# A change to a kernel

A Trainium2 kernel in raw Bass. Each change is traced through the code before it is run; then its result is given, and at the end why.

## The inputs

From the reference program:

~~~python
kernel_name = 'mk_flamingo_gated_d1_seqx_r8_4ef6cb'
~~~

The reference program's inputs, by name, type and shape:

~~~text
x: float32 [32, 128, 128]
ctx_1024: float32 [32, 120, 128]
mask_Bx1x1xS2_ik0: int32 [32, 1, 1, 120]
g_xattn: float32 [1]
g_ffn: float32 [1]
L0_xattn_Wq: float32 [128, 128]
L0_xattn_bq: float32 [128]
L0_xattn_Wk: float32 [128, 128]
L0_xattn_bk: float32 [128]
L0_xattn_Wv: float32 [128, 128]
L0_xattn_bv: float32 [128]
L0_ffn_w_up: float32 [512, 128]
L0_ffn_w_down: float32 [128, 512]
~~~

## The kernel

This version passes the check below. Parts that the changes do not touch are left out, as marked.

~~~python
from contextlib import ExitStack
import concourse.bass as bass
from concourse import mybir
F32 = mybir.dt.float32
F32R = mybir.dt.float32r
BF16 = mybir.dt.bfloat16
I32 = mybir.dt.int32
ALU = mybir.AluOpType
ACT = mybir.ActivationFunctionType
AX = mybir.AxisListType
B, S, D = 32, 128, 128
KV = 120
H, HD = 16, 8
F = 512
NB = 4
QUADS = B // NB
R = 4
# ... lines 18 to 24 stand in the diff
VC = 32
MASKED_SCORE = -1e30
MASKED_EXP = -1e38
def flamingo_kernel(nc, x, context, mask, g_xattn, g_ffn, wq, bq, wk, bk, wv, bv, w_up, w_down, out):
    ctx = ExitStack()
    with ctx:
        def sb(name, shape, dt=F32):
            return ctx.enter_context(nc.sbuf_tensor(name, shape, dt))
        def psum(name, shape):
            return ctx.enter_context(nc.psum_tensor(name, shape, F32))
        def sem(name):
            return ctx.enter_context(nc.semaphore(name))
        xs = sb("xs", [S, B + 1, D])
        ident = sb("ident", [128, 128])
        ident_b = sb("ident_b", [128, 128], BF16)
        ident_d = sb("ident_d", [128, 128])
        ones = sb("ones", [128, 128])
        w_raw = sb("w_raw", [128, 3, D])
        w_t = sb("w_t", [128, 3, D])
        qk_bias_raw = sb("qk_bias_raw", [128, 2])
        qk_bias = sb("qk_bias", [128, 2])
        v_bias = sb("v_bias", [128, D])
        gates = sb("gates", [128, 2])
        tanh_g = sb("tanh_g", [128, 2])
        gated_bias = sb("gated_bias", [128, D])
        mask_rows = sb("mask_rows", [B, KV], I32)
        mask_rows_f = sb("mask_rows_f", [B, KV])
        exp_bias = sb("exp_bias", [KV, B])
        exp_bias_quad = [sb(f"exp_bias_quad{p}", [KV, NB]) for p in range(2)]
        mask_all = sb("mask_all", [QUADS, NB * KV], I32)
        masked = sb("masked", [QUADS, NB * KV])
        masked_rows = sb("masked_rows", [2, QUADS, NB * KV])
        minus_half = sb("minus_half", [128, B + 1])
        half = sb("half", [128, B + 1])
        context_in = sb("context_in", [KV, 2, NB, D])
# ... lines 60 to 63 left out
        xn = sb("xn", [S, NB, D])
        xn_t = sb("xn_t", [D, NB * S])
        context_t = sb("context_t", [D, NB, KV])
        q_all = sb("q_all", [128, NB * S])
        k_all = [sb(f"k_all{p}", [128, NB * KV]) for p in range(2)]
        q_pairs = [sb(f"q_pairs{p}", [128, PAIRS, NB * S], F32R) for p in range(2)]
        q_diag = [sb(f"q_diag{p}", [128, R, NB * S]) for p in range(2)]
        k_rows = [sb(f"k_rows{p}", [128, PAIRS * R * NB * KV], F32R) for p in range(2)]
        k_pairs = [k.rearrange("p (u n c) -> p u n c", u=PAIRS, n=R) for k in (k_rows[0][:], k_rows[1][:])]
# ... lines 73 to 80 left out
        att = sb("att", [S, D])
        stats2 = sb("stats2", [S, B + 1, 2, 3])
        mean2 = sb("mean2", [S, B + 1])
        mean_gap = sb("mean_gap", [S, B + 1])
        var2 = sb("var2", [S, B + 1])
        root = sb("root", [S, B + 1])
        var2_eps = sb("var2_eps", [S, B + 1])
        root_eps = sb("root_eps", [S, B + 1])
        ffn_den = sb("ffn_den", [S, B + 1])
        ffn_scale = sb("ffn_scale", [S, B + 1])
        wu_raw = sb("wu_raw", [128, FC, D])
        wd_raw = sb("wd_raw", [D, F])
        tern = sb("tern", [128, 2, F])
        tern_neg = sb("tern_neg", [128, 2, F])
        abs_sum = sb("abs_sum", [128, 2])
# ... lines 96 to 112 stand in the diff
        rms_inv = sb("rms_inv", [S, NB])
        rms_eps = sb("rms_eps", [S, NB])
        eps = sb("eps", [S, NB])
        ps_k = psum("ps_k", [128, R * 512])
        ps_q = psum("ps_q", [128, PAIRS * 512])
# ... lines 118 to 125 stand in the diff
        ld_w = sem("ld_w")
        ld_masks = sem("ld_masks")
        ld_mask_all = sem("ld_mask_all")
        ld_gates = sem("ld_gates")
        ld_qk_bias = sem("ld_qk_bias")
        ld_v_bias = sem("ld_v_bias")
# ... lines 132 to 159 left out
        xb_ok = sem("xb_ok")
# ... lines 161 to 169 left out
        v_ok = sem("v_ok")
# ... lines 171 to 174 left out
        max_ok = sem("max_ok")
# ... lines 176 to 183 left out
        o_ok = sem("o_ok")
        t_ps = sem("t_ps")
# ... lines 186 to 193 left out
        scale2_ok = sem("scale2_ok")
        abs_ok = sem("abs_ok")
        abs_ps = sem("abs_ps")
        thresh_ok = sem("thresh_ok")
        neg_ok = sem("neg_ok")
        tern_ok = sem("tern_ok")
        ternt_ps = sem("ternt_ps")
        ternt_ok = sem("ternt_ok")
        y_ok = sem("y_ok")
# ... lines 203 to 212 stand in the diff
        sqsum_ok = sem("sqsum_ok")
        down_ps = sem("down_ps")
        ssq_ps = sem("ssq_ps")
        meansq_ok = sem("meansq_ok")
        rms_ok = sem("rms_ok")
        rmse_ok = sem("rmse_ok")
        pairs_ok = sem("pairs_ok")
        rinv_ok = sem("rinv_ok")
# ... lines 221 to 227 stand in the diff
        early_query = (1, 2)
        first_tasks = ((CT, 0, k_bank[0]), (XT, 0, ps_p[:]), (KP, 0, k_bank[1]), (QP, 0, k_bank[3]),
                       (VP, 0, k_bank[2]), (CT, 1, k_bank[0]), (XT, 1, k_bank[1]), (KP, 1, ps_p[:]))
        def by_dimension(ap):
            return ap.rearrange("p (r n i) -> p r i n", r=R, n=R)
        SEGMENTS = (slice(0, B + 1 - 2 * NB), slice(B + 1 - 2 * NB, B + 1 - NB), slice(B + 1 - NB, B + 1))
        block = ctx.enter_context(nc.Block())
        def quads(eng, step):
            with eng.Fori(0, QUADS // 2 - 1) as it:
                for par in range(2):
                    step(it, par, 2)
            step(QUADS // 2 - 1, 0, 1)
            step(QUADS // 2 - 1, 1, 0)
        def quads_deep(eng, step):
            with eng.Fori(0, QUADS // 2 - 2) as it:
                for par in range(2):
                    step(it, par, 4)
            for last in range(4):
                step(QUADS // 2 - 2 + last // 2, last % 2, 3 - last)
        def spread_pairs(eng, par):
            for u in range(PAIRS):
# ... lines 249 to 254 left out
        def _(sp):
            def load_x(q, loaded):
                sp.dma_start(xs[:, bass.ds(q * NB + 1, NB), :], x[bass.ds(q * NB, NB)].rearrange("b s d -> s b d")) \
# ... lines 258 to 263 left out
            for n, b in enumerate((bq, bk)):
# ... lines 265 to 267 left out
            for n, g in enumerate((g_xattn, g_ffn)):
# ... lines 269 to 273 left out
            sp.dma_start(v_bias[:], bv.rearrange("(o n) -> o n", o=1).to_broadcast([128, D])).then_inc(ld_v_bias, 16)
# ... lines 275 to 279 left out
            def spread_mask(q, par):
                sp.dma_start(k_pairs[par][1::64].bitcast(F32).rearrange("p u n c -> p (u n) c"),
                             masked_rows[:, bass.ds(q, 1), :].to_broadcast([2, PAIRS * R, NB * KV])) \
# ... lines 283 to 319 left out
            quads_deep(sp, step)
            with sp.Fori(0, QUADS - 1) as q:
                sp.wait_ge(res_ok, RES0 + NB * (q + 1))
                sp.dma_start(out[bass.ds(q * NB, NB)].rearrange("b s d -> s b d"),
                             xs[:, bass.ds(q * NB + 1, NB), :]).then_inc(st_out, 16)
            for b in (B - NB, B - NB // 2):
                sp.wait_ge(res_ok, RES0 + b + NB // 2)
                sp.dma_start(out[b:b + NB // 2].rearrange("b s d -> s b d"), xs[:, b + 1:b + 1 + NB // 2, :]) \
                    .then_inc(st_out, 16)
            sp.wait_ge(st_out, 16 * (QUADS + 1))
        @block.gpsimd
        def _(pool):
            pool.memset(ident[:], 0.0).then_inc(ident_zero, 1)
            pool.wait_ge(ident_zero, 1)
            pool.affine_select(out=ident[:], in_=ident[:], compare_op=ALU.not_equal, fill=1.0, base=0,
                               pattern=[[-1, 128]], channel_multiplier=1).then_inc(ident_ok, 1)
            pool.memset(k_rows[0][:].bitcast(F32), 0.0).then_inc(pad_ok[0], 1)
# ... lines 337 to 342 left out
            def add_bias(q):
                pool.wait_ge(xn_ok, NB * (q + 1))
                pool.tensor_tensor(xs[:, bass.ds(q * NB + 1, NB), :], xs[:, bass.ds(q * NB + 1, NB), :],
                                   gated_bias[:].rearrange("p (o n) -> p o n", o=1).to_broadcast([S, NB, D]),
                                   ALU.add).then_inc(xb_ok, 1)
# ... lines 348 to 354 left out
            pool.memset(ones[:], 1.0).then_inc(ones_ok, 1)
# ... lines 356 to 361 left out
            pool.memset(k_rows[1][:].bitcast(F32), 0.0).then_inc(pad_ok[1], 1)
# ... lines 363 to 378 left out
            def step(k, par, ahead):
                q = 2 * k + par
                if ahead:
                    pool.wait_ge(exp_ok, PAIRS * NB * q + EXP0)
                    exp_biases(q + 1, 1 - par)
                if ahead < 2:
                    roots(1 - ahead)
                if ahead >= 3:
# ... lines 387 to 409 stand in the diff
                act.dma_start(w_raw[:, n, :], w).then_inc(ld_w, 16)
            act.wait_ge(ident_ok, 1)
            act.activation(ident_d[:].rearrange("p (r i n) -> p r i n", r=R, n=R), by_dimension(ident[:]), ACT.Copy) \
                .then_inc(ident_d_ok, 1)
            act.activation(ident_b[:], ident[:], ACT.Copy).then_inc(ident_b_ok, 1)
            act.activation(v_blocks[0][:].rearrange("p b h c -> p (b h c)"),
                           ident[0:KV, 0:1].to_broadcast([KV, NB * H * VC]), ACT.Copy, scale=0.0).then_inc(vzero_ok, 1)
            for n, done in ((1, 1), (0, 2)):
                act.wait_ge(wt_ps, done)
                act.activation(w_t[:, n, :].rearrange("p (r i n) -> p r i n", r=R, n=R),
                               by_dimension(k_bank[n][:, 0:D]), ACT.Copy).then_inc(wt_ok, 1)
            act.wait_ge(ld_gates, 32)
            act.activation(tanh_g[:], gates[:], ACT.Tanh).then_inc(tanh_ok, 1)
            act.wait_ge(wt_ps, 3)
            act.wait_ge(tanh_ok, 1)
            act.activation(w_t[:, 2, :], k_bank[2][:, 0:D], ACT.Copy, scale=tanh_g[:, 0:1]).then_inc(wt_ok, 1)
            act.wait_ge(bias_ps, 1)
            act.activation(qk_bias[:], k_bank[3][:, 0:2], ACT.Copy).then_inc(bias_ok, 1)
            def evacuate(task, q, par, bank):
                if task == XT:
                    act.wait_ge(xt_ps, q + 1)
                    act.activation(xn_t[:], bank, ACT.Copy).then_inc(xt_ok, 1)
                elif task == CT:
                    act.wait_ge(ct_ps, q + 1)
                    act.activation(context_t[:].rearrange("p b k -> p (b k)"), bank[:, 0:NB * KV], ACT.Copy) \
                        .then_inc(ct_ok, 1)
                elif task == QP:
                    act.wait_ge(q_ps, q + 1)
                    act.activation(q_all[:], bank, ACT.Identity, bias=qk_bias[:, 0:1]).then_inc(q_ok, 1)
                elif task == KP:
                    act.wait_ge(k_ps, q + 1)
                    act.activation(k_all[par][:], bank[:, 0:NB * KV], ACT.Identity, bias=qk_bias[:, 1:2]) \
                        .then_inc(k_ok, 1)
                else:
                    act.wait_ge(vzero_ok, 1 + par)
                    act.wait_ge(v_ps, q + 1)
                    act.activation(bass.AP(v_blocks[par], 0, [[NB * H * VC, KV], [2 * VC, NB * H // 2],
                                                              [VC + HD, 2], [1, HD]]),
                                   bank[0:KV].rearrange("p (m a i) -> p m a i", a=2, i=HD), ACT.Copy) \
                        .then_inc(v_ok, 1)
            act.wait_ge(bias_ok, 1)
            for task, q, bank in first_tasks:
                evacuate(task, q, q, bank)
                if (task, q) == (QP, 0):
                    act.wait_ge(pad_ok[0], 3)
                    act.wait_ge(q_ok, 1)
                    spread_pairs(act, 0)
                    spread_diag(act, 0)
            act.wait_ge(diag_ok[0], 16 * R)
# ... lines 459 to 467 stand in the diff
            def maxima_to_rows():
                act.activation(max_rows[:], turned_max, ACT.Copy).then_inc(maxrows_ok, 1)
            act.wait_ge(maxt_ps, 1)
            maxima_to_rows()
            def step(k, par, ahead):
                q = 2 * k + par
                for b in range(NB):
# ... lines 475 to 480 left out
                    for u in range(PAIRS):
                        act.activation(probs[b % 2][:, 2 * u:2 * u + 2].rearrange("p r n s -> p (r n s)"),
                                       ps_k[0:KV, u * 1024:(u + 1) * 1024], ACT.Exp,
                                       bias=exp_bias_quad[par][:, b:b + 1], scale=SCALE).then_inc(exp_ok, 1)
                        if u == 0 and more and late == 0:
                            evacuate(XT, q + 2, par, ps_p[:])
                    if more and late == 1:
                        act.wait_ge(diag_ok[1 - par], 16 * R * (k + par + 1))
# ... lines 489 to 499 stand in the diff
                    if more and late == 0:
# ... lines 501 to 509 stand in the diff
                for c in range(FC):
                    act.wait_ge(up_ps, FC * q + c + 1)
                    act.activation(act_h[par][:, c, :], k_bank[c], ACT.Gelu).then_inc(gelu_ok, 1)
            def square(q, par):
                act.wait_ge(sqsum_ok, SUM0 + q)
                for c in range(FC):
# ... lines 516 to 533 stand in the diff
            def warm_up(n):
                for _ in range(n):
                    pe.matmul(ps_p[:, 0:128], ident[:], ident[:], start=True, stop=True)
            pe.wait_ge(ident_ok, 1)
            warm_up(10)
            pe.wait_ge(ld_w, 48)
            for n in (1, 0, 2):
                pe.transpose(k_bank[n][:, 0:D], w_raw[:, n, :], ident[:]).then_inc(wt_ps, 1)
            pe.wait_ge(ld_qk_bias, 32)
            pe.wait_ge(ident_d_ok, 1)
            pe.matmul(k_bank[3][:, 0:2], ident_d[:], qk_bias_raw[:], start=True, stop=True).then_inc(bias_ps, 1)
            def prepare(task, q, k, par, bank):
                if task == XT:
                    pe.wait_ge(xn_ok, NB * (q + 1))
                    for b in range(NB):
                        mm = pe.transpose(bank[:, b * S:(b + 1) * S], xn[:, b, :], ident[:])
                    mm.then_inc(xt_ps, 1)
                elif task == CT:
                    pe.wait_ge(ld_ctx[par], 16 * (k + 1))
                    for b in range(NB):
                        mm = pe.transpose(bank[:, b * KV:(b + 1) * KV], context_in[:, par, b, :], ident[0:KV, 0:KV])
                    mm.then_inc(ct_ps, 1)
                elif task == QP:
                    pe.wait_ge(xt_ok, q + 1)
                    pe.matmul(bank, w_t[:, 0, :], xn_t[:], start=True, stop=True).then_inc(q_ps, 1)
                elif task == KP:
                    pe.wait_ge(ct_ok, q + 1)
                    pe.matmul(bank[:, 0:NB * KV], w_t[:, 1, :], context_t[:].rearrange("p b k -> p (b k)"),
                              start=True, stop=True).then_inc(k_ps, 1)
                else:
                    pe.wait_ge(ct_ok, q + 1)
                    for b in range(NB):
                        mm = pe.matmul(bank[0:KV, b * D:(b + 1) * D], context_t[:, b, :], w_t[:, 2, :],
                                       start=True, stop=True)
                    mm.then_inc(v_ps, 1)
            def by_query(b, par, u):
                for s in range(2):
                    rows = slice(64 * s, 64 * s + 64)
                    mm = pe.matmul(ps_q[:, s * 512:s * 512 + R * KV], q_pairs[par][rows, u, b * S:(b + 1) * S],
                                   k_pairs[par][rows, u, :, b * KV:(b + 1) * KV], start=True, stop=True)
                mm.then_inc(s_ps, 1)
            def by_key(b, par):
                for r in range(R):
                    rows = slice(32 * r, 32 * r + 32)
                    pe.matmul(k_bank[r][0:KV], k_all[par][rows, b * KV:(b + 1) * KV],
                              q_diag[par][rows, :, b * S:(b + 1) * S], start=True, stop=False)
            def turn_maxima(b):
                for r in range(R):
                    mm = pe.matmul(turned_max[32 * r:32 * r + 32], neg_max[b % 2][:, r, :], ident_b[:], start=True, stop=True)
                return mm
            def shift():
                for n in range(R):
                    for r in range(R):
                        rows = slice(32 * r, 32 * r + R)
                        mm = pe.matmul(k_bank[r][0:KV, n * S:(n + 1) * S], row_of[rows, n, :], max_rows[rows, :],
                                       start=False, stop=(n == R - 1))
                mm.then_inc(st_ps, 1)
            def products(b, par, u):
                for a in range(2):
                    for j in range(J):
                        h = 8 * u + 2 * j + a
                        mm = pe.matmul(ps_o[32 * j:32 * j + 32, u * S:(u + 1) * S], v_blocks[par][:, b, h, :],
                                       probs[b % 2][:, h // R, h % R, :], start=(a == 0), stop=(a == 1))
                return mm
            def turn_back(t):
                pe.wait_ge(o_ok, t + 1)
                for n in range(2):
                    mm = pe.transpose(ps_o[:, n * S:(n + 1) * S], att_t[:, n, :], ident[:])
                mm.then_inc(t_ps, 1)
            pe.wait_ge(wt_ok, 3)
            pe.wait_ge(bias_ok, 1)
            for task, q, bank in first_tasks:
                if (task, q) == (CT, 1):
                    pe.wait_ge(v_ok, 1)
                prepare(task, q, 0, q, bank)
                if (task, q) == (KP, 0):
                    pe.wait_ge(maskf_ok, 1)
                    pe.transpose(ps_o[0:KV, 0:B], mask_rows_f[:], ident[0:B, 0:B]).then_inc(maskt_ps, 1)
            pe.wait_ge(k_ok, 2)
            warm_up(12)
            def first_of_quad(npar, times):
                pe.wait_ge(first_ok[npar], 16 * (R + 1 + PAIRS) * times)
# ... lines 616 to 622 left out
            prepare(QP, 1, 0, 1, ps_p[:])
            rest_of_quad(0, 1)
            pe.wait_ge(max_ok, 1)
# ... lines 626 to 630 left out
            pe.wait_ge(max_ok, 2)
# ... lines 632 to 637 left out
            prepare(VP, 1, 0, 1, ps_p[:])
            pe.wait_ge(max_ok, 3)
            by_query(1, 0, 1)
            pe.wait_ge(max_ok, 4)
            pe.wait_ge(ones_ok, 1)
            for n in range(2):
                pe.matmul(ps_o[:, n * S:(n + 1) * S], ones[:], ones[:], start=True, stop=True)
            turn_maxima(1).then_inc(o_ps, O0)
# ... lines 646 to 651 stand in the diff
                    mm = pe.transpose(ps_p[:, b * S:(b + 1) * S], y[:, b, :], ident[:])
                mm.then_inc(yt_ps, 1)
            def next_task(task, q, k, par):
                if task == XT:
                    pe.wait_ge(v_ok, q)
# ... lines 657 to 664 left out
                prepare(task, q, k, par, ps_p[:])
            def step(k, par, ahead):
                q = 2 * k + par
                for b in range(NB):
# ... lines 669 to 671 left out
                    pe.wait_ge(exp_ok, EXP0 + PAIRS * (t + 1))
# ... lines 673 to 676 left out
                        pe.wait_ge(maxrows_ok, t + 2)
                        shift()
                    if more[2]:
                        pe.wait_ge(max_ok, PAIRS * (t + 3))
                    if more[3] and b in early_query:
# ... lines 682 to 702 stand in the diff
                        by_query((b + 3) % NB, pars[3], 0)
                    pe.wait_ge(att_ok, t + 1)
                    if b == 0:
                        pe.wait_ge(v_ok, q + 1)
                    for u in range(PAIRS):
                        mm = products(b, par, u)
                    if more[2]:
                        mm = turn_maxima(b + 2)
                    mm.then_inc(o_ps, 1)
                    if b in after_products and ahead >= 2:
                        next_task(after_products[b], q + 2, k + 1, par)
                    if more[3]:
                        if b == 1:
# ... lines 716 to 777 stand in the diff
            def measure_x(q, loaded, times, batches):
                dve.wait_ge(loaded, 16 * times)
                for b in batches:
                    dve.bn_stats(stats[:, b, :], xs[:, q * NB + b + 1, :]).then_inc(stats_ok, 1)
            def moments_of_x(q):
# ... lines 783 to 785 left out
                dve.tensor_scalar(var_eps[:], moments[:, :, 1], LN_EPS, None, ALU.add).then_inc(vareps_ok, 1)
            def normalise(q, batches):
                dve.wait_ge(rstd_ok, q + 1)
                dve.wait_ge(xt_ps, q)
                for b in batches:
                    dve.tensor_scalar(xn[:, b, :], xs[:, q * NB + b + 1, :], moments[:, b, 0:1],
                                      rstd[:, b:b + 1], ALU.subtract, ALU.mult).then_inc(xn_ok, 1)
            def maximum(t, b, u):
                dve.wait_ge(s_ps, PAIRS * t + u + 1)
                dve.tensor_reduce(neg_max[b % 2][:, 2 * u:2 * u + 2, 0:R],
                                  ps_q[:].rearrange("p (r c) -> p r c", r=2)[:, :, 0:R * KV]
                                  .rearrange("p r (n k) -> p r n k", n=R),
                                  AX.X, ALU.max, negate=True).then_inc(max_ok, 1)
            turned = ps_o[:, 0:2 * S].rearrange("p (m c) -> p m c", c=VC)
            def finish(t):
                dve.wait_ge(t_ps, t + 1)
# ... lines 802 to 804 left out
                dve.tensor_tensor(att[:].rearrange("p (m a i) -> p m a i", a=2, i=HD),
                                  turned[:, :, 0:2 * HD].rearrange("p m (a i) -> p m a i", a=2),
                                  inv_den[:].rearrange("p (m a o) -> p m a o", a=2, o=1).to_broadcast([S, H // 2, 2, HD]),
                                  ALU.mult).then_inc(att_ok, 1)
            def residual(t):
                dve.wait_ge(att_ok, t + 1)
                dve.tensor_tensor(xs[:, t, :], xs[:, t, :], att[:], ALU.add).then_inc(x2_ok, 1)
            def measure(t):
                dve.wait_ge(x2_ok, X20 + t + 1)
                dve.bn_stats(stats2[:, t], xs[:, t, :]).then_inc(stats2_ok, 1)
# ... lines 815 to 824 left out
            dve.tensor_scalar(masked[:], mask_all[:], 0.0, MASKED_SCORE, ALU.is_equal, ALU.mult).then_inc(masked_ok, 1)
# ... lines 826 to 828 left out
            for b in range(NB):
                dve.tensor_scalar(xn[:, b, :], xs[:, b + 1, :], moments[:, b, 0:1],
                                  rstd[:, b:b + 1], ALU.subtract, ALU.mult).then_inc(xn_ok, 1)
            dve.wait_ge(maskt_ps, 1)
            dve.tensor_scalar(exp_bias[:], ps_o[0:KV, 0:B], 0.0, MASKED_EXP, ALU.is_equal, ALU.mult).then_inc(expb_ok, 1)
            dve.wait_ge(tanh_ok, 1)
            dve.wait_ge(ld_v_bias, 16)
            dve.tensor_scalar(gated_bias[:], v_bias[:], tanh_g[:, 0:1], None, ALU.mult).then_inc(gbias_ok, 1)
# ... lines 837 to 839 left out
            dve.tensor_reduce(row_sum[:], ident[:].rearrange("p (r c) -> p c r", r=R)[:, 0:R], AX.X, ALU.add) \
# ... lines 841 to 845 left out
            dve.memset(mean_gap[:], 0.0).then_inc(gelu_ok, GELU0)
            dve.memset(xs[:, 0, :], 0.0).then_inc(x2_ok, X20)
# ... lines 848 to 852 left out
            maximum(1, 1, 0)
            moments_of_x(2)
            maximum(1, 1, 1)
            maximum(2, 2, 0)
            normalise(2, range(NB))
# ... lines 858 to 873 stand in the diff
            def ternary_weights(n):
                dve.wait_ge(neg_ok, n + 1)
                dve.scalar_tensor_tensor(out=tern[:, n, :], in0=raws[n], scalar=thresh[:, n:n + 1],
                                         in1=tern_neg[:, n, :], op0=ALU.is_gt, op1=ALU.subtract) \
                    .then_inc(tern_ok, 1)
            def moments_of(n):
                cols = SEGMENTS[n]
                dve.wait_ge(stats2_ok, cols.stop)
                even, odd = stats2[:, cols, 0], stats2[:, cols, 1]
                dve.tensor_tensor(mean2[:, cols], even[:, :, 1], odd[:, :, 1], ALU.add).then_inc(moments2_ok, 1)
                dve.tensor_tensor(mean_gap[:, cols], even[:, :, 1], odd[:, :, 1], ALU.subtract).then_inc(moments2_ok, 1)
                dve.tensor_tensor(var2[:, cols], even[:, :, 2], odd[:, :, 2], ALU.add).then_inc(moments2_ok, 1)
                dve.wait_ge(moments2_ok, 5 * n + 3)
                dve.tensor_scalar(mean2[:, cols], mean2[:, cols], 0.5, None, ALU.mult).then_inc(gap_ok, 1)
                dve.scalar_tensor_tensor(out=mean_gap[:, cols], in0=mean_gap[:, cols], scalar=0.25,
                                         in1=mean_gap[:, cols], op0=ALU.mult, op1=ALU.mult).then_inc(gap_ok, 1)
                dve.wait_ge(gap_ok, 2 * n + 2)
                dve.scalar_tensor_tensor(out=var2[:, cols], in0=var2[:, cols], scalar=1.0 / D, in1=mean_gap[:, cols],
                                         op0=ALU.mult, op1=ALU.add).then_inc(moments2_ok, 1)
                dve.wait_ge(moments2_ok, 5 * n + 4)
                dve.tensor_scalar(var2_eps[:, cols], var2[:, cols], LN_EPS, None, ALU.add).then_inc(moments2_ok, 1)
            def scales_of(n):
                cols = SEGMENTS[n]
                dve.wait_ge(root_ok, 2 * n + 2)
                dve.scalar_tensor_tensor(out=ffn_den[:, cols], in0=root_eps[:, cols], scalar=RMS_EPS,
                                         in1=root[:, cols], op0=ALU.mult, op1=ALU.add).then_inc(den2_ok, 1)
                dve.wait_ge(den2_ok, n + 1)
                dve.reciprocal(ffn_scale[:, cols], ffn_den[:, cols]).then_inc(scale2_ok, 1)
            def norm(q):
                for b in range(NB):
# ... lines 904 to 923 stand in the diff
                        measure_x(q + 3, ld_x_late[1 - par], k + par + 1, (0, 1))
                    if ahead >= 3 and b == 3:
                        normalise(q + 3, (2, 3))
                    if ahead >= 3 and b == 1:
                        dve.wait_ge(stats_ok, NB * (q + 4))
                    if ahead or b < 1:
                        maximum(t + 3, b + 3, 1)
                    measure(t)
                    if ahead >= 3 and b == 0:
                        measure_x(q + 3, ld_x_late[1 - par], k + par + 1, (2, 3))
                    if ahead >= 3 and b == 1:
# ... lines 935 to 969 stand in the diff
                    dve.tensor_tensor(pair_sum[:, n, :], squares[:, 2 * n, :], squares[:, 2 * n + 1, :], ALU.add) \
                        .then_inc(pairs_ok, 1)
# ... lines 972 to 1018 stand in the diff
def kernel(**inputs):
    import numpy as np
    import concourse.bacc as bacc
    from concourse.bass_utils import run_bass_kernel_spmd
    nc = bacc.Bacc("TRN2", target_bir_lowering=False, num_devices=1)
    arrays, args = {}, []
    for name in _INS:
        a = np.ascontiguousarray(inputs[name])
        if name.startswith("mask"):
            a = a.reshape(B, KV)
        arrays[f"in_{name}"] = a
        args.append(nc.dram_tensor(f"in_{name}", a.shape, mybir.dt.from_np(a.dtype), kind="ExternalInput").ap())
    out = nc.dram_tensor("out_0", (B, S, D), F32, kind="ExternalOutput").ap()
# ... lines 1032 to 1034 left out
~~~

## The check

Each version is built for the chip and then run in the instruction-level simulator with its race detector on. The run must end, and the outputs must be finite and agree with the reference within bounds. A version can fail by a data race, a semaphore race, a deadlock, NaN or inf, wrong values, a read of memory that it has not written, or a refusal by the build. The simulator fills memory that was never written with NaN and refuses most reads of bytes that still belong to an earlier tile.

## Change 1, to the kernel above

~~~diff
--- before.py
+++ after.py
@@ -18,7 +18,6 @@
 PAIRS = 2
 J = 4
 FC = F // 128
-FS = 3
 LN_EPS = 1e-5
 RMS_EPS = 1e-8
 SCALE = float(HD) ** -0.5
@@ -96,17 +95,14 @@
         thresh = sb("thresh", [128, 2])
         neg_thresh = sb("neg_thresh", [128, 2])
         wu_t = sb("wu_t", [D, F], F32R)
-        wd_t = sb("wd_t", [128, FC, D], F32R)
+        wd_t = sb("wd_t", [128, FC, D])
         y = sb("y", [S, NB, D])
-        y_hi = sb("y_hi", [128, NB * S], F32R)
-        y_lo = sb("y_lo", [128, NB * S], F32R)
+        y_hi = [sb(f"y_hi{p}", [128, NB * S], F32R) for p in range(2)]
+        y_lo = [sb(f"y_lo{p}", [128, NB * S], F32R) for p in range(2)]
         act_h = [sb(f"act_h{p}", [128, FC, NB * S]) for p in range(2)]
         squares = sb("squares", [128, FC, NB * S])
-        h_hi, h_lo = ([k[:, n * FS * NB * S:(n + 1) * FS * NB * S].rearrange("p (c t) -> p c t", c=FS)
-                       for k in (k_rows[0][:], k_rows[1][:])] for n in range(2))
-        ffn_t = sb("ffn_t", [D, NB * S])
         square_sum = sb("square_sum", [128, 2, NB * S])
-        pair_sum = sb("pair_sum", [128, 2, NB * S])
+        pair_sum = tern_neg
         gelu_warm = sb("gelu_warm", [128, 1])
         mean_sq = sb("mean_sq", [S, NB])
         rms = sb("rms", [S, NB])
@@ -118,8 +114,7 @@
         ps_o = psum("ps_o", [128, 512])
         ps_p = psum("ps_p", [128, 512])
         k_bank = [ps_k[:, r * 512:(r + 1) * 512] for r in range(R)]
-        down_bank = ps_q[:, 0:512]
-        back_bank = ps_q[:, 512:1024]
+        abs_total = ps_o[:, 3 * S:3 * S + 2]
         turned_max = ps_o[:, 2 * S:3 * S]
         ld_x = [sem(f"ld_x{p}") for p in range(2)]
         ld_x_late = [sem(f"ld_x_late{p}") for p in range(2)]
@@ -203,10 +198,6 @@
         yt_ps = sem("yt_ps")
         yhi_ok = sem("yhi_ok")
         ylo_ok = sem("ylo_ok")
-        hhi_ok = sem("hhi_ok")
-        hlo_ok = sem("hlo_ok")
-        ft_ok = sem("ft_ok")
-        back_ps = sem("back_ps")
         up_ps = sem("up_ps")
         gelu_ok = sem("gelu_ok")
         sq_ok = sem("sq_ok")
@@ -221,7 +212,7 @@
         res_ok = sem("res_ok")
         st_out = sem("st_out")
         EXP0, O0, X20 = 1, 1, 1
-        GELU0, SUM0, MEANSQ0, FT0, RES0 = FC, 1, 1, 1, 1
+        GELU0, SUM0, MEANSQ0, RES0 = FC, 1, 1, NB
         XT, CT, QP, KP, VP = "x", "context", "Q", "K", "V"
         before_products = {0: XT, 1: QP, 2: KP}
         after_products = {0: CT, 3: VP}
@@ -387,23 +378,14 @@
                     deviations(q + 3)
                     add_bias(q + 3)
             quads_deep(pool, step)
-            def low_parts(q, par):
-                for c in range(FS):
-                    pool.wait_ge(hhi_ok, FS * q + c + 1)
-                    pool.tensor_tensor(h_lo[par][:, c, :], act_h[par][:, c, :], h_hi[par][:, c, :].bitcast(F32),
-                                       ALU.subtract).then_inc(hlo_ok, 1)
-            low_parts(0, 0)
             roots(2)
-            low_parts(1, 1)
             def stage(k, par, ahead):
                 q = 2 * k + par
                 pool.wait_ge(meansq_ok, MEANSQ0 + q + 1)
                 pool.tensor_tensor(rms[:], mean_sq[:], half[:, 0:NB], ALU.pow).then_inc(rms_ok, 1)
                 pool.wait_ge(rms_ok, q + 1)
                 pool.tensor_tensor(rms_eps[:], rms[:], eps[:], ALU.add).then_inc(rmse_ok, 1)
-                if ahead >= 2:
-                    low_parts(q + 2, par)
-            quads_deep(pool, stage)
+            quads(pool, stage)
         @block.scalar
         def _(act):
             for n, w in ((1, wk), (0, wq), (2, wv)):
@@ -459,9 +441,9 @@
             act.wait_ge(first_ok[0], 16 * (R + 1 + PAIRS))
             evacuate(QP, 1, 1, ps_p[:])
             act.activation(gelu_warm[:], tanh_g[:, 0:1], ACT.Exp).then_inc(exp_ok, EXP0)
-            def high_part(q):
+            def high_part(q, par):
                 act.wait_ge(yt_ps, q + 1)
-                act.activation(y_hi[:], ps_p[:], ACT.Copy).then_inc(yhi_ok, 1)
+                act.activation(y_hi[par][:], ps_p[:], ACT.Copy).then_inc(yhi_ok, 1)
             def out_of_bank(t):
                 act.wait_ge(o_ps, O0 + t)
                 act.activation(att_t[:].rearrange("p a s -> p (a s)"), ps_o[:, 0:2 * S], ACT.Copy).then_inc(o_ok, 1)
@@ -489,11 +471,17 @@
                         evacuate(QP, q + 2, par, ps_p[:])
                     if more and late == 2:
                         evacuate(KP, q + 2, par, ps_p[:])
+                    if ahead == 0 and b == 0:
+                        act.wait_ge(ternt_ps, 1)
+                        act.activation(wu_t[:], ps_p[:], ACT.Copy).then_inc(ternt_ok, 1)
+                    if ahead == 0 and b == 1:
+                        act.wait_ge(ternt_ps, 2)
+                        act.activation(wd_t[:].rearrange("p c d -> p (c d)"), ps_p[:], ACT.Copy, scale=tanh_g[:, 1:2]) \
+                            .then_inc(ternt_ok, 1)
+                    if ahead == 0 and b > 1:
+                        high_part(b - 2, b - 2)
                     if ahead == 0 and b == 3:
-                        for n, (dst, bank) in enumerate(((wu_t[:], ps_p[:]),
-                                                         (wd_t[:].rearrange("p c d -> p (c d)"), down_bank))):
-                            act.wait_ge(ternt_ps, n + 1)
-                            act.activation(dst, bank, ACT.Copy).then_inc(ternt_ok, 1)
+                        act.activation(gelu_warm[:], tanh_g[:, 0:1], ACT.Gelu)
                     out_of_bank(t)
                     if ahead or b < 3:
                         maxima_to_rows()
@@ -501,9 +489,6 @@
                         evacuate(CT, q + 2, par, ps_p[:])
                     if more and late == 3:
                         evacuate(VP, q + 1, 1 - par, ps_p[:])
-                    if ahead == 0 and b == 3:
-                        high_part(0)
-                        act.activation(gelu_warm[:], tanh_g[:, 0:1], ACT.Gelu)
             quads(act, step)
             out_of_bank(B)
             def gelus(q, par):
@@ -516,18 +501,15 @@
                     act.wait_ge(gelu_ok, GELU0 + FC * q + c + 1)
                     act.activation(squares[:, c, :], act_h[par][:, c, :], ACT.Square).then_inc(sq_ok, 1)
             gelus(0, 0)
-            high_part(1)
             square(0, 0)
             def stage(k, par, ahead):
                 q = 2 * k + par
                 if ahead:
                     gelus(q + 1, 1 - par)
                 if ahead == 2:
-                    high_part(q + 2)
+                    high_part(q + 2, par)
                 if ahead:
                     square(q + 1, 1 - par)
-                act.wait_ge(down_ps, q + 1)
-                act.activation(ffn_t[:], down_bank, ACT.Copy, scale=tanh_g[:, 1:2]).then_inc(ft_ok, 1)
             quads(act, stage)
         @block.tensor
         def _(pe):
@@ -646,6 +628,11 @@
             by_query(2, 0, 0)
             pe.wait_ge(max_ok, 5)
             by_query(2, 0, 1)
+            def turn_weights(n):
+                pe.wait_ge(tern_ok, n + 1)
+                for c in range(FC):
+                    mm = pe.transpose(ps_p[:, c * 128:(c + 1) * 128], tern[:, n, c * 128:(c + 1) * 128], ident[:])
+                mm.then_inc(ternt_ps, 1)
             def turn_y(q):
                 pe.wait_ge(y_ok, NB * (q + 1))
                 for b in range(NB):
@@ -682,21 +669,25 @@
                         if b == 1:
                             first_of_quad(pars[3], k + par + 1)
                         by_query((b + 3) % NB, pars[3], 0)
+                    if ahead == 1 and b == 0:
+                        pe.wait_ge(o_ok, t + 1)
+                        pe.wait_ge(abs_ok, 2)
+                        pe.matmul(abs_total, ones[:], abs_sum[:], start=True, stop=True).then_inc(abs_ps, 1)
                     turn_back(t)
                     if b in before_products and ahead >= 2:
                         next_task(before_products[b], q + 2, k + 1, par)
+                    if ahead == 1 and b == 3:
+                        pe.wait_ge(v_ok, QUADS)
+                        turn_weights(0)
                     if ahead == 0 and b == 0:
-                        pe.wait_ge(v_ok, QUADS)
-                        pe.wait_ge(abs_ok, 2)
-                        pe.matmul(ps_p[:, 0:2], ones[:], abs_sum[:], start=True, stop=True).then_inc(abs_ps, 1)
+                        pe.wait_ge(ternt_ok, 1)
+                        turn_weights(1)
+                    if ahead == 0 and b == 1:
+                        pe.wait_ge(ternt_ok, 2)
+                        turn_y(0)
                     if ahead == 0 and b == 2:
-                        pe.wait_ge(max_ok, PAIRS * B)
-                        for n, bank in enumerate((ps_p[:], down_bank)):
-                            pe.wait_ge(tern_ok, n + 1)
-                            for c in range(FC):
-                                mm = pe.transpose(bank[:, c * 128:(c + 1) * 128], tern[:, n, c * 128:(c + 1) * 128],
-                                                  ident[:])
-                            mm.then_inc(ternt_ps, 1)
+                        pe.wait_ge(ylo_ok, 1)
+                        turn_y(1)
                     if more[3] and b not in early_query:
                         if b == 1:
                             first_of_quad(pars[3], k + par + 1)
@@ -716,62 +707,43 @@
                             rest_of_quad(pars[3], k + par + 1)
                         pe.wait_ge(max_ok, PAIRS * (t + 3) + 1)
                         by_query((b + 3) % NB, pars[3], 1)
-                    if ahead == 0 and b == 3:
-                        pe.wait_ge(ternt_ok, 2)
-                        turn_y(0)
             quads(pe, step)
-            def up(q):
+            def up(q, par):
                 pe.wait_ge(yhi_ok, q + 1)
                 pe.wait_ge(ylo_ok, q + 1)
                 for c in range(FC):
                     w = wu_t[:, c * 128:(c + 1) * 128]
                     pe.wait_ge(gelu_ok, FC * q + c + 1)
-                    pe.matmul(k_bank[c], w, y_hi[:], start=True, stop=False)
-                    pe.matmul(k_bank[c], w, y_lo[:], start=False, stop=True).then_inc(up_ps, 1)
-            def sum_squares(b, par):
-                return pe.matmul(ps_o[:, b:b + 1], square_sum[:, par, b * S:(b + 1) * S],
-                                 ones[:, 0:1], start=True, stop=True)
-            def down(q, par, last=False):
-                pe.wait_ge(ft_ok, FT0 + q)
-                for c in range(FS, FC):
-                    pe.wait_ge(gelu_ok, GELU0 + FC * q + c + 1)
-                    pe.matmul(down_bank, wd_t[:, c, :].bitcast(F32), act_h[par][:, c, :], start=(c == FS), stop=False)
+                    pe.matmul(k_bank[c], w, y_hi[par][:], start=True, stop=False)
+                    pe.matmul(k_bank[c], w, y_lo[par][:], start=False, stop=True).then_inc(up_ps, 1)
+            def sum_squares(q, par):
                 pe.wait_ge(sqsum_ok, SUM0 + q + 1)
                 pe.wait_ge(meansq_ok, MEANSQ0 + q)
-                if last:
-                    for b in range(NB):
-                        mm = sum_squares(b, par)
-                    mm.then_inc(ssq_ps, 1)
-                for c in range(FS):
-                    pe.wait_ge(hhi_ok, FS * q + c + 1)
-                    pe.matmul(down_bank, wd_t[:, c, :], h_hi[par][:, c, :], start=False, stop=False)
-                    pe.wait_ge(hlo_ok, FS * q + c + 1)
-                    mm = pe.matmul(down_bank, wd_t[:, c, :], h_lo[par][:, c, :], start=False, stop=(c == FS - 1))
-                    if c < FS - 1 and not last:
-                        sum_squares(c, par)
+                for b in range(NB):
+                    mm = pe.matmul(ps_o[:, b:b + 1], square_sum[:, par, b * S:(b + 1) * S], ones[:, 0:1],
+                                   start=True, stop=True)
+                mm.then_inc(ssq_ps, 1)
+            def down(q, par, n):
+                pe.wait_ge(gelu_ok, GELU0 + FC * (q + 1))
+                pe.wait_ge(res_ok, RES0 + NB * (q - 1) + 2 * (n + 1))
+                for b in (2 * n, 2 * n + 1):
+                    for c in range(FC):
+                        mm = pe.matmul(ps_q[:, n * 512 + (b % 2) * D:n * 512 + (b % 2 + 1) * D],
+                                       act_h[par][:, c, b * S:(b + 1) * S], wd_t[:, c, :],
+                                       start=(c == 0), stop=(c == FC - 1))
                 mm.then_inc(down_ps, 1)
-                if not last:
-                    for b in range(FS - 1, NB):
-                        mm = sum_squares(b, par)
-                    mm.then_inc(ssq_ps, 1)
-            def turn_out(q):
-                pe.wait_ge(ft_ok, FT0 + q + 1)
-                pe.wait_ge(res_ok, RES0 + NB * q)
-                for b in range(NB):
-                    mm = pe.transpose(back_bank[:, b * D:(b + 1) * D], ffn_t[:, b * S:(b + 1) * S], ident[:])
-                mm.then_inc(back_ps, 1)
-            up(0)
+            up(0, 0)
             turn_back(B)
-            turn_y(1)
             pe.wait_ge(att_ok, B + 1)
             def stage(k, par, ahead):
                 q = 2 * k + par
                 if ahead:
-                    up(q + 1)
+                    up(q + 1, 1 - par)
                 if ahead == 2:
                     turn_y(q + 2)
-                down(q, par, last=(ahead == 0))
-                turn_out(q)
+                down(q, par, 0)
+                sum_squares(q, par)
+                down(q, par, 1)
             quads(pe, stage)
         @block.vector
         def _(dve):
@@ -858,16 +830,16 @@
             maximum(2, 2, 1)
             dve.wait_ge(x2_ok, X20)
             raws = [wu_raw[:].rearrange("p c d -> p (c d)"), wd_raw[:]]
-            def weight_sums():
+            def weight_sum(n):
                 dve.wait_ge(ld_ffn, 32)
-                for n in range(2):
-                    dve.tensor_reduce(abs_sum[:, n:n + 1], raws[n], AX.X, ALU.add, apply_absolute_value=True) \
-                        .then_inc(abs_ok, 1)
+                dve.tensor_reduce(abs_sum[:, n:n + 1], raws[n], AX.X, ALU.add, apply_absolute_value=True) \
+                    .then_inc(abs_ok, 1)
+            def thresholds():
+                dve.wait_ge(abs_ps, 1)
+                dve.tensor_scalar(thresh[:], abs_total, 1.0 / (F * D), 0.5, ALU.mult, ALU.mult).then_inc(thresh_ok, 1)
+                dve.tensor_scalar(neg_thresh[:], abs_total, 1.0 / (F * D), -0.5, ALU.mult, ALU.mult) \
+                    .then_inc(thresh_ok, 1)
             def weights_below():
-                dve.wait_ge(abs_ps, 1)
-                dve.tensor_scalar(thresh[:], ps_p[:, 0:2], 1.0 / (F * D), 0.5, ALU.mult, ALU.mult).then_inc(thresh_ok, 1)
-                dve.tensor_scalar(neg_thresh[:], ps_p[:, 0:2], 1.0 / (F * D), -0.5, ALU.mult, ALU.mult) \
-                    .then_inc(thresh_ok, 1)
                 dve.wait_ge(thresh_ok, 2)
                 for n in range(2):
                     dve.tensor_scalar(tern_neg[:, n, :], raws[n], neg_thresh[:, n:n + 1], None, ALU.is_lt).then_inc(neg_ok, 1)
@@ -904,20 +876,23 @@
                     dve.tensor_scalar(y[:, b, :], xs[:, q * NB + b + 1, :],
                                       mean2[:, bass.ds(q * NB + b + 1, 1)], ffn_scale[:, bass.ds(q * NB + b + 1, 1)],
                                       ALU.subtract, ALU.mult).then_inc(y_ok, 1)
-            def low_part(q):
+            def low_part(q, par):
                 dve.wait_ge(yhi_ok, q + 1)
-                dve.tensor_tensor(y_lo[:], ps_p[:], y_hi[:].bitcast(F32), ALU.subtract).then_inc(ylo_ok, 1)
+                dve.tensor_tensor(y_lo[par][:], ps_p[:], y_hi[par][:].bitcast(F32), ALU.subtract).then_inc(ylo_ok, 1)
             def step(k, par, ahead):
                 q = 2 * k + par
                 for b in range(NB):
                     t = NB * q + b
+                    if ahead == 1 and b == 0:
+                        dve.wait_ge(t_ps, t + 1)
+                        thresholds()
                     finish(t)
+                    if b == 1:
+                        dve.wait_ge(xb_ok, q + 1)
                     if b not in early_query:
                         residual(t)
                     if ahead or b < 1:
                         maximum(t + 3, b + 3, 0)
-                    if b == 1:
-                        dve.wait_ge(xb_ok, q + 1)
                     if b in early_query:
                         residual(t)
                     if ahead >= 3 and b == 0:
@@ -935,35 +910,38 @@
                         moments_of_x(q + 3)
                     if ahead >= 3 and b == 2:
                         normalise(q + 3, (0, 1))
+                    if ahead == 2 and b < 2:
+                        weight_sum(b)
+                    if ahead == 1 and b == 0:
+                        weights_below()
                     if ahead == 1 and b == 1:
                         moments_of(0)
                     if ahead == 1 and b == 2:
-                        weight_sums()
-                    if ahead == 0 and b == 0:
-                        weights_below()
-                        moments_of(1)
-                    if ahead == 0 and b == 1:
                         ternary_weights(0)
+                    if ahead == 1 and b == 3:
                         ternary_weights(1)
-                    if ahead == 0 and b == 2:
                         scales_of(0)
-                        scales_of(1)
                         dve.wait_ge(scale2_ok, 1)
                         norm(0)
+                    if ahead == 0 and b == 1:
+                        moments_of(1)
+                        dve.wait_ge(yt_ps, 1)
+                        norm(1)
+                    if ahead == 0 and b == 2:
+                        low_part(0, 0)
+                        scales_of(1)
+                        dve.wait_ge(yt_ps, 2)
+                        norm(2)
                     if ahead == 0 and b == 3:
-                        low_part(0)
-                        norm(1)
+                        low_part(1, 1)
             quads_deep(dve, step)
             dve.memset(thresh[:], 0.0).then_inc(sqsum_ok, SUM0)
             dve.memset(rms_inv[:], 0.0).then_inc(res_ok, RES0)
             dve.memset(mean_sq[:], 0.0).then_inc(meansq_ok, MEANSQ0)
-            dve.memset(neg_thresh[:], 0.0).then_inc(ft_ok, FT0)
             finish(B)
             residual(B)
-            def high_parts(q, par):
-                for c in range(FS):
-                    dve.wait_ge(gelu_ok, GELU0 + FC * q + c + 1)
-                    dve.tensor_copy(h_hi[par][:, c, :], act_h[par][:, c, :]).then_inc(hhi_ok, 1)
+            measure(B)
+            moments_of(2)
             def add_squares(q, par):
                 for n in range(2):
                     dve.wait_ge(sq_ok, FC * q + 2 * n + 2)
@@ -972,47 +950,40 @@
                 dve.wait_ge(pairs_ok, 2 * q + 2)
                 dve.tensor_tensor(square_sum[:, par, :], pair_sum[:, 0, :], pair_sum[:, 1, :], ALU.add) \
                     .then_inc(sqsum_ok, 1)
-            high_parts(0, 0)
-            low_part(1)
-            measure(B)
-            moments_of(2)
-            dve.wait_ge(yt_ps, 2)
-            norm(2)
-            add_squares(0, 0)
-            scales_of(2)
-            high_parts(1, 1)
-            low_part(2)
-            add_squares(1, 1)
-            dve.wait_ge(scale2_ok, 3)
             def mean_squares(q):
                 dve.wait_ge(ssq_ps, q + 1)
                 dve.tensor_scalar(mean_sq[:], ps_o[:, 0:NB], 1.0 / F, None, ALU.mult) \
                     .then_inc(meansq_ok, 1)
+            def next_norm(q):
+                dve.wait_ge(yt_ps, q)
+                norm(q)
+            add_squares(0, 0)
+            low_part(2, 0)
+            mean_squares(0)
+            scales_of(2)
+            dve.wait_ge(scale2_ok, 3)
+            next_norm(3)
             def stage(k, par, ahead):
                 q = 2 * k + par
-                if ahead:
-                    mean_squares(q)
-                if ahead >= 3:
-                    dve.wait_ge(yt_ps, q + 3)
-                    norm(q + 3)
-                if ahead >= 2:
-                    high_parts(q + 2, par)
                 dve.wait_ge(rmse_ok, q + 1)
-                if ahead == 0:
-                    dve.wait_ge(res_ok, RES0 + NB * q)
+                dve.wait_ge(res_ok, RES0 + NB * q)
                 dve.reciprocal(rms_inv[:], rms_eps[:]).then_inc(rinv_ok, 1)
                 dve.wait_ge(rinv_ok, q + 1)
-                if ahead == 1:
-                    mean_squares(q + 1)
-                dve.wait_ge(back_ps, q + 1)
                 for b in range(NB):
-                    dve.scalar_tensor_tensor(out=xs[:, q * NB + b + 1, :], in0=back_bank[:, b * D:(b + 1) * D],
+                    if b % 2 == 0:
+                        dve.wait_ge(down_ps, 2 * q + b // 2 + 1)
+                    dve.scalar_tensor_tensor(out=xs[:, q * NB + b + 1, :],
+                                             in0=ps_q[:, (b // 2) * 512 + (b % 2) * D:(b // 2) * 512 + (b % 2 + 1) * D],
                                              scalar=rms_inv[:, b:b + 1], in1=xs[:, q * NB + b + 1, :],
                                              op0=ALU.mult, op1=ALU.add).then_inc(res_ok, 1)
+                if ahead:
+                    add_squares(q + 1, 1 - par)
                 if ahead >= 3:
-                    low_part(q + 3)
-                if ahead >= 2:
-                    add_squares(q + 2, par)
+                    low_part(q + 3, 1 - par)
+                if ahead:
+                    mean_squares(q + 1)
+                if ahead >= 4:
+                    next_norm(q + 4)
             quads_deep(dve, stage)
 _INS = ["x", "ctx_1024", "mask_Bx1x1xS2_ik0", "g_xattn", "g_ffn", "L0_xattn_Wq", "L0_xattn_bq", "L0_xattn_Wk",
         "L0_xattn_bk", "L0_xattn_Wv", "L0_xattn_bv", "L0_ffn_w_up", "L0_ffn_w_down"]
~~~

### Trace

1. The diff, hunk by hunk.
 - `FS` goes.
 - `wd_t` becomes F32, and `y_hi`/`y_lo` become pairs.
 - `h_hi`, `h_lo` and `ffn_t` go. `pair_sum` becomes an alias of `tern_neg`.
 - `down_bank` and `back_bank` go. `abs_total` is ps_o columns 384-385.
 - `hhi_ok`, `hlo_ok`, `ft_ok` and `back_ps` go; RES0 becomes 4.
 - Pool: low parts go; `quads(pool, stage)`.
 - ACT: weight copies spread over b=0,1 of quad 7, high parts at b=2,3, tanh scale folded into `wd_t`.
 - PE: abs matmul at t=24, weight turns at t=27 and 28, y turns at t=29 and 30. `down` has activations stationary and writes [s,d] into two ps_q banks.
 - DVE: weight work moved to quads 5-6, `xb_ok` wait moved up, new FFN stage order.

2. Aliases and shapes. `tern_neg` is [128,2,512], and `pair_sum` was [128,2,NB*S=512]. The last read of `tern_neg` is `ternary_weights(1)` at t=27 on DVE; the first pair write is `add_squares(0, 0)` after all steps. SBUF change per partition: +4 KiB for the second y buffers, -2 for `ffn_t`, -4 for `pair_sum`. Space shrinks.

3. Abs sum. `weight_sum(b)` runs in quad 5 (`ahead == 2`), so abs_ok reaches 2. At t=24 PE waits `o_ok, t + 1` and `abs_ok, 2`, then writes ps_o columns 384-385. Does it damage an open group? `products` closes with a==1 and `turn_maxima` closes each; start clears only bits, not data. Could the columns be overwritten before DVE reads? `thresholds()` precedes `finish(24)`, and the next `products` waits `att_ok, t + 1` from that finish. DVE waits `t_ps, t + 1`, so `turn_back(24)` has also finished with the bank. ACT may still read turned_max after o_ok. Is this a new overlap? It is a PE write to ps_o beside an ACT read in the same bank, which the Trainium skill's PSUM page calls a collision on silicon. The abs matmul is issued at the very point where `turn_back(t)` writes the bank in every step under the same wait, before and after the change. The kernel above, stated to pass, contains that pair, so the check does not fail it; the added matmul touches no byte of the read.

4. Weight pipeline. DVE t=24 gives neg_ok 2, t=26 tern_ok 1, t=27 tern_ok 2. PE t=27 waits `v_ok, QUADS`: VP(7) is prepared at t=23 and evacuated by ACT as `VP, q + 1` in quad 6. The exact b is in left-out lines, but old code also needed it by quad 7. The pattern of XT in the next b's exponentials puts it at b=0. PE writes ps_p, ternt_ps=1. ACT t=28 copies to `wu_t`, ternt_ok=1. PE t=28 passes `turn_back(28)`, whose o_ok 29 comes after that ACT copy, then waits ternt_ok 1 and turns weights 1. ACT t=29 copies `wd_t`, ternt_ok=2; PE t=29 waits 2 and turns y(0). Is there a cycle? DVE t=26 needs only PE t=26's `turn_back` and queries, before PE t=27's wait. No cycle.

5. y pipeline. `norm(0)` at DVE t=27 needs root_ok 2. Pool quad 6 waits exp_ok 49 (t=23 exps), then roots(0) needs `moments_of(0)` from t=25, where stats2_ok is 26 ≥ 25. DVE t=29: `moments_of(1)` needs 29 stats and has 30; wait yt_ps 1 is given by PE t=29. ACT t=30 `high_part(0,0)`, then out_of_bank(30). PE t=30 turn_back, wait ylo_ok 1. DVE t=30 finish(30), then `low_part(0, 0)`; PE turns y(1), y_ok 8 from t=29. DVE then `scales_of(1)` (pool quad 7, root_ok 4), yt_ps 2, norm(2). ACT t=31 high_part(1), DVE t=31 low_part(1). Each wait precedes nothing that feeds it.

6. The moved `dve.wait_ge(xb_ok, q + 1)` stands before `maximum(t + 3...)`. For q≥3 pool adds bias in step q-3, waiting only on earlier exps. For q=0..2 the bias is in left-out prologue lines; it waits `xn_ok, NB*(q+1)`, normalised in the DVE prologue. Nothing printed makes it depend on maximum(4). The residual at b==1 still follows the wait.

7. PE `down`. q=0,n=0 waits res_ok 4-4+2=2; n=1 waits 4. Both are met by the single `memset(rms_inv)` increment of 4, which follows every maximum on DVE. So ps_q is free. q=1: 6 and 8, exactly after b=0,1 and b=2,3 were read. q=7: 30 and 32. Banks n=0,1 are separate, so DVE reads one while PE fills the other. Within a bank, b's group closes before b+1 starts, so the bit clearing described on the skill's PSUM page harms no partial sum. Operands: F32 both, K=128 features, output [s,d]; `wd_t` carries tanh per partition from broadcast gates. down_ps counts 2 per quad, and DVE waits 2q+1, 2q+2.

8. Double buffers. `high_part(2,0)` overwrites y_hi[0] after gelus(1), which implies up(1), hence up(0), and low_part(0) through PE's ylo waits. low_part(2,0) waits yhi_ok 3, the same. ps_p: turn_y(q+2) follows up(q+1), which waits yhi and ylo q+2. act_h[0] for q=2 is written after up_ps 9, issued after both downs of q=0; matmuls finish in order. y: `next_norm(q)` waits yt_ps q.

9. Stage trip 0. DVE: add_squares(0), low_part(2) (norm(2) was done, so turn_y(2) can run), mean_squares(0) after PE sum_squares(0) (sqsum 2, meansq 1), scales_of(2), norm(3). Stage 0: rmse_ok 1, residuals, add_squares(1) (sq_ok 8; ACT square(1) needs sqsum 2). low_part(3): ACT stage 1 high part, PE turn_y(3), y_ok 16 given by norm(3). mean_squares(1): PE down(1,0) needs res 6, held. Then norm(4) waits yt_ps 4, given. A middle trip q=3: norm(7), low_part(6), the same form. q=4: low_part(7). q=6: add_squares(7), mean_squares(7) with down(7,0) at res 30, met. q=7: only residuals.

10. Shared small buffers. mean_sq is rewritten by mean_squares(q+1) after DVE waited rmse_ok q+1; rms_eps is rewritten by pool after meansq from a point past the reciprocal. square_sum[par] is rewritten after ssq_ps of its previous reader; `squares` after sqsum_ok 1+q. ps_o for sum_squares(0) follows `att_ok, B + 1`.

11. Stores. SP waits 4+4(q+1), final 34 and 36, total increments 4+32=36. The norm of quad 7 needs scale2_ok 3, waited before norm(3). Removed waits on ft_ok and back_ps have no reader left in printed lines.

12. Weighing. No wait without an increment, no reuse without an order, and the arithmetic is equivalent with a full-precision down product. The riskiest new access is `down` overwriting ps_q, closed by `pe.wait_ge(res_ok, RES0 + NB * (q - 1) + 2 * (n + 1))`. Residual doubt lies in the left-out lines and in the ps_o sharing. The forecast is a pass.

Verdict before the run: it passes the check (chance of passing: 85 in 100).

### Result

The version passed the check. It also gave the right result on a Trainium2 chip.

## Why change 1 passed

A near version failed with a data race:

~~~text
PsumBankConflict: PSUM bank conflict (core 0): DVE READ(ps_o) and the earlier PE WRITE(ps_o) both use PSUM bank 6, partitions 0-31, and nothing orders them: the earlier instruction is PE instruction #1308 and engine DVE is only synchronized with PE instructions through #1306.
Prior Instruction I-1555 :  PE Matmult out=[dt.float32@ps_o_set+128:[[512, 128], [1, 128]]] in=[dt.float32@ident_set:[[128, 128], [1, 128]], dt.float32@att_t_set+128:[[256, 128], [1, 128]]] start_tensor_calc=True stop_tensor_calc=True is_transpose=True tile_size=(128, 128) tile_position=(0, 0)  update:S[t_ps]++1
[cut]
~~~

From that version to this one:

~~~diff
--- before.py
+++ after.py
@@ -885,4 +885,5 @@
                     t = NB * q + b
                     if ahead == 1 and b == 0:
+                        dve.wait_ge(t_ps, t + 1)
                         thresholds()
                     finish(t)
~~~

The easiest place to break was `abs_total`, a slice of `ps_o`, the bank that `turn_back(t)` writes. At t = 24 PE issues the ones-matmul with `.then_inc(abs_ps, 1)`, then at once the two transposes of `turn_back(24)`. `thresholds()` waits only for `abs_ps`. That makes the sums ready, but the bank is not free.

The line that keeps it right is `dve.wait_ge(t_ps, t + 1)` before `thresholds()`. The increment of `t_ps` rides on the second transpose.

The near version differs only by lacking that line. Its message says DVE is synchronized with PE through #1306, while #1308 writes `ps_o` from `att_t_set+128` and updates `t_ps`. That is the n = 1 transpose; #1306 is likely the sums' matmul and the DVE read likely the first of `thresholds()`. The columns are disjoint, yet the message names bank 6 as the conflict. The PSUM page of the Trainium skill gives the rule: guard by bank × quadrant, not by address.

After the read, `finish(24)` follows on DVE, and PE's next `products` waits for `att_ok, t + 1`, so no PE write meets the thresholds' reads.

The trace in hindsight. The forecast was right. Step 3 decided it: it names the `t_ps` wait ahead of `thresholds()` and sees that the bank is then finished with.

The same step is false in "ACT may still read turned_max after o_ok" and "The kernel above, stated to pass, contains that pair". ACT's `maxima_to_rows()` of step t raises `maxrows_ok` to t + 2, and PE waits `maxrows_ok, t + 2` before `shift()`, ahead of the ones-matmul and `turn_back(t)`. At t = 24 that count is 26, so the read has ended. The condition over that wait is left out.

Step 6 is false in "waiting only on earlier exps": the printed `add_bias` also waits `xn_ok, NB * (q + 1)`. For q≥3 that count comes from `normalise(q + 3, (2, 3))` in DVE's quad three earlier, so it is met and the conclusion stands.

Step 4 guesses the b of the VP evacuation from left-out lines. The result settles that doubt and step 12's doubt over `ps_o` sharing. Step 12 ranked `down` riskiest, though the near failure lay in `thresholds()`.

To carry over. When a small result is placed in a PSUM bank and quadrant that the same engine writes again right after, check that the reader waits for the last of those writes, not only for the one that made its data, or that the later writes wait for the reader; disjoint columns do not help.
